# A change to a kernel

A Trainium2 kernel in Tile. Each change is traced through the code before it is run; then its result is given, and at the end why.

## The inputs

From the reference program:

~~~python
kernel_name = 'mk_gnn_resnorm_d1_gnn_r8_f15b8b'
def setup_inputs(seed: int=0):
    np.random.seed(seed)
    _w = jnp.asarray
    def _rec_inputs():
        import jax
        import jax.numpy as jnp
        _gk = jax.random.key(seed)
        x = -0.0002117 + 1 * jax.random.normal(jax.random.fold_in(_gk, 1), (6250, 256), jnp.float32)
        src = jax.random.randint(jax.random.fold_in(_gk, 2), (100000,), 0, 6250, jnp.int32)
        dst = jnp.minimum((6250 * jax.random.uniform(jax.random.fold_in(_gk, 3), (100000,)) ** 2.0).astype(jnp.int32), 49999)
        _o = jnp.argsort(dst, stable=True)
        src = src[_o]
        dst = dst[_o]
        return (x, src, dst)
    x, src, dst = _rec_inputs()
    def _L0_gnn_setup():
        import jax, jax.numpy as jnp
        import numpy as np
        N_NODES = 12500
        N_EDGES = 200000
        NFEAT, NHID, NCLASS = (256, 512, 256)
        def _init_params(key):
            ks = jax.random.split(key, 8)
            s = 0.02
            p = {'W1a': jax.random.normal(ks[0], (NFEAT, NHID), jnp.float32) * s, 'b1a': jnp.zeros((NHID,), jnp.float32), 'W1b': jax.random.normal(ks[1], (NHID, NHID), jnp.float32) * s, 'b1b': jnp.zeros((NHID,), jnp.float32), 'W2a': jax.random.normal(ks[2], (NHID, NHID), jnp.float32) * s, 'b2a': jnp.zeros((NHID,), jnp.float32), 'W2b': jax.random.normal(ks[3], (NHID, NCLASS), jnp.float32) * s, 'b2b': jnp.zeros((NCLASS,), jnp.float32), 'eps1': jnp.zeros((), jnp.float32), 'eps2': jnp.zeros((), jnp.float32)}
            return p
        def _gin_agg(h, src, dst, eps, n_nodes):
            agg = jax.ops.segment_sum(h[src], dst, num_segments=n_nodes)
            return (1.0 + eps) * h + agg
        key = jax.random.key(seed)
        kx, ke, kp = jax.random.split(key, 3)
        x = jax.random.normal(kx, (N_NODES, NFEAT), jnp.float32)
        edge_index = jax.random.randint(ke, (2, N_EDGES), 0, N_NODES, jnp.int64)
        inp = {'x': x, 'edge_index': edge_index}
        inp.update(_init_params(kp))
        return inp
    _L0_gnn_all = _L0_gnn_setup()
    _L0_gnn_in = {k: v for k, v in _L0_gnn_all.items() if k in ('W1a', 'b1a', 'W1b', 'b1b', 'W2a', 'b2a', 'W2b', 'b2b', 'eps1', 'eps2')}
    del _L0_gnn_all
    return {'x': x, 'src': src, 'dst': dst, 'L0_gnn_W1a': _L0_gnn_in['W1a'], 'L0_gnn_b1a': _L0_gnn_in['b1a'], 'L0_gnn_W1b': _L0_gnn_in['W1b'], 'L0_gnn_b1b': _L0_gnn_in['b1b'], 'L0_gnn_W2a': _L0_gnn_in['W2a'], 'L0_gnn_b2a': _L0_gnn_in['b2a'], 'L0_gnn_W2b': _L0_gnn_in['W2b'], 'L0_gnn_b2b': _L0_gnn_in['b2b'], 'L0_gnn_eps1': _L0_gnn_in['eps1'], 'L0_gnn_eps2': _L0_gnn_in['eps2']}
~~~

## The kernel

This version passes the check below. Parts that the changes do not touch are left out, as marked.

~~~python
import math
from contextlib import ExitStack
import concourse.bass as bass
import concourse.tile as tile
from concourse import mybir
from concourse.masks import make_identity
from concourse._compat import with_exitstack
F32 = mybir.dt.float32
I32 = mybir.dt.int32
AF = mybir.ActivationFunctionType
ALU = mybir.AluOpType
AX = mybir.AxisListType
P = 128
EPS_LN = 1e-5
GRP = 6
AHEAD = 20
HEAVY = 4
W = 10
RANGE = 4
PACE = 1.1
TILES = 4
SIGMAS = 6.5
NACC = 4
GGRP = 4
GAHEAD = 6
BLK = 512
def deviation(e, E):
    return SIGMAS * math.sqrt(max(e, 1) * max(1.0 - e / E, 0.0)) + 24
def counted(N, E):
    def node(e):
        return N * min((e + deviation(e, E)) / E, 1.0) ** 2
    def span(e, n):
        per = E * E / (2.0 * N * e)
        root = (SIGMAS + math.sqrt(SIGMAS * SIGMAS + 4 * n)) / 2
        return root * root / per + 2
    total = pairs = 0
    while node((total + GRP) * P) < HEAVY * P and span((total + GRP) * P, P) <= W:
        total += GRP
    while pairs + 2 <= total and span((pairs + 2) * P, 2 * P) <= W:
        pairs += 2
    return total, pairs
def places(N, E):
    step = GRP * P
    groups = -(-E // step)
    def node(e, side):
        return N * min(max((e + side * deviation(e, E)) / E, 0.0), 1.0) ** 2
    lo = [int(node(step * g, -1)) // P for g in range(groups)]
    hi = [min(int(node(step * g, 1)), N - 1) // P + 1 for g in range(groups)]
    return lo, hi
@with_exitstack
def tile_gin_residual_layernorm(
    ctx: ExitStack,
    tc: tile.TileContext,
    x: bass.AP,
# ... lines 55 to 67 left out
):
    nc = tc.nc
    N, D = x.shape
    E = src.shape[0]
    H = w1a.shape[1]
    KD, KH = D // P, H // P
    NT = -(-N // P)
    NCH = -(-E // P)
    lo, hi = places(N, E)
    NG = len(lo)
    NC, NC2 = counted(N, E)
    G0 = NC // GRP
    NCP = NG * GRP
    KM = max(h - l for l, h in zip(lo, hi)) + 1
    PAD = N
    ROWS = -(-(N + 1 + P) // P) * P
    const = ctx.enter_context(tc.tile_pool(name="const", bufs=1))
    dram = ctx.enter_context(tc.tile_pool(name="dram", bufs=1, space=bass.MemoryType.DRAM))
    h1 = dram.tile([N, H], F32, name="h1")
    srcs = const.tile([P, NCP], I32, name="srcs")
    dsti = const.tile([P, NCP], I32, name="dsti")
    dstf = const.tile([P, NCP], F32, name="dstf")
    slot = const.tile([P, NCP], F32, name="slot")
    nc.gpsimd.memset(srcs, 0)
    nc.gpsimd.memset(dsti, 0)
    ident = const.tile([P, P], F32, name="ident")
    make_identity(nc, ident)
    iota = const.tile([P, P], F32, name="iota")
    nc.gpsimd.iota(iota, pattern=[[1, P]], base=0, channel_multiplier=0,
                   allow_small_or_imprecise_dtypes=True)
    part = const.tile([P, 1], F32, name="part")
    nc.gpsimd.iota(part, pattern=[[0, 1]], base=0, channel_multiplier=1,
                   allow_small_or_imprecise_dtypes=True)
    first = const.tile([P, P], F32, name="first")
    nc.vector.memset(first, 0.0)
    nc.vector.memset(first[0:1, :], 1.0)
    ones = const.tile([P, 1], F32, name="ones")
    nc.vector.memset(ones, 1.0)
    lowest = const.tile([P, NG], F32, name="lowest")
    highest = const.tile([P, NG], F32, name="highest")
# ... lines 108 to 115 left out
    mask = const.tile([P, KM, NG], F32, name="mask")
    flag = const.tile([1, 1], I32, name="flag")
    near = const.tile([P, NC], F32, name="near")
    start = const.tile([1, NC], I32, name="start")
    with tc.tile_pool(name="prep", bufs=2) as prep, tc.tile_pool(
        name="prepp", bufs=2, space=bass.MemoryType.PSUM
    ) as prepp:
        full = E // P
        rest = E - full * P
        for a, to in ((dst, dsti), (src, srcs)):
            for c0 in range(0, NCH, P):
                m = min(P, NCH - c0)
                raw = prep.tile([P, P], I32, tag="raw", name="raw", bufs=4)
# ... lines 129 to 142 left out
                rawf = prep.tile([P, P], F32, tag="rawf", name="rawf", bufs=4)
                nc.vector.tensor_copy(rawf[:m], raw[:m])
                tp = prepp.tile([P, P], F32, tag="tp", name="tp")
# ... lines 146 to 148 left out
        sloti = prep.tile([P, NCP], I32, tag="sloti", name="sloti", bufs=1)
# ... lines 150 to 155 left out
        bp = prepp.tile([P, NG], F32, tag="bp", name="bp", bufs=1)
# ... lines 157 to 159 left out
        base = prep.tile([P, NG], F32, tag="base", name="base", bufs=1)
        nc.vector.tensor_copy(base, bp)
        basei = prep.tile([P, NG], I32, tag="basei", name="basei", bufs=1)
        nc.vector.tensor_copy(basei, base)
        tb = prep.tile([P, NG], I32, tag="tb", name="tb", bufs=1)
        nc.vector.tensor_scalar(tb, basei, 7, None, op0=ALU.arith_shift_right)
        wb = prep.tile([P, NG], I32, tag="wb", name="wb", bufs=1)
        nc.vector.tensor_scalar(wb, basei, P - 1, None, op0=ALU.bitwise_and)
        own = prep.tile([P, NG], F32, tag="own", name="own", bufs=1)
        nc.vector.scalar_tensor_tensor(own, wb, part, tb, op0=ALU.is_gt, op1=ALU.add)
# ... lines 170 to 172 left out
        diff = prep.tile([P, NG, GRP], F32, tag="diff", name="diff", bufs=1)
# ... lines 174 to 182 left out
        bad = prep.tile([P, 7], F32, tag="bad", name="bad", bufs=1)
        worst = prep.tile([P, 7], F32, tag="worst", name="worst", bufs=1)
        nc.vector.tensor_reduce(worst[:, 0:1], flat, axis=AX.X, op=ALU.max)
        nc.vector.tensor_reduce(worst[:, 1:2], flat, axis=AX.X, op=ALU.min)
        room = prep.tile([P, 2, NG], F32, tag="room", name="room", bufs=1)
# ... lines 188 to 192 left out
        cp = prepp.tile([P, NC], F32, tag="cp", name="cp", bufs=1)
# ... lines 194 to 206 left out
        nc.vector.tensor_reduce(worst[:, 6:7], dstf[:, :NC], axis=AX.X, op=ALU.max)
        nc.vector.tensor_scalar(bad[:, 4:5], worst[:, 4:5], float(W - 1), None, op0=ALU.is_gt)
        nc.vector.tensor_scalar(bad[:, 5:6], worst[:, 5:6], 0.0, None, op0=ALU.is_lt)
        nc.vector.tensor_scalar(
            bad[:, 6:7], worst[:, 6:7], float(HEAVY * P - 1), None, op0=ALU.is_gt
        )
        fp = prepp.tile([1, 7], F32, tag="fp", name="fp", bufs=1)
        nc.tensor.matmul(fp, ones, bad, start=True, stop=True)
        fsum = prep.tile([1, 1], F32, tag="fsum", name="fsum", bufs=1)
        nc.vector.tensor_reduce(fsum, fp, axis=AX.X, op=ALU.add)
        nc.vector.tensor_copy(flag, fsum)
    e1 = const.tile([P, 2], F32, name="e1")
    nc.scalar.dma_start(e1[:, 0:1], eps1.partition_broadcast(P))
    nc.scalar.dma_start(e1[:, 1:2], eps2.partition_broadcast(P))
    nc.vector.tensor_scalar(e1, e1, 1.0, None, op0=ALU.add)
    def weight(w, kk, width, name):
        t = const.tile([P, kk, width], F32, name=name)
        nc.scalar.dma_start(t, w.rearrange("(k p) f -> p k f", p=P))
        return t
    w1a_s = weight(w1a, KD, H, "w1a_s")
    w1b_s = weight(w1b, KH, H, "w1b_s")
    w2a_s = weight(w2a, KH, H, "w2a_s")
    w2b_s = weight(w2b, KH, D, "w2b_s")
    b1a_s = const.tile([P, KH], F32, name="b1a_s")
    b2a_s = const.tile([P, KH], F32, name="b2a_s")
    with nc.allow_non_contiguous_dma(reason="biases, one value per partition"):
        nc.scalar.dma_start(b1a_s, b1a.rearrange("(k p) -> p k", p=P))
        nc.scalar.dma_start(b2a_s, b2a.rearrange("(k p) -> p k", p=P))
    b1b_s = const.tile([P, H], F32, name="b1b_s")
    b2b_s = const.tile([P, D], F32, name="b2b_s")
    nc.scalar.dma_start(b1b_s, b1b.partition_broadcast(P))
    nc.scalar.dma_start(b2b_s, b2b.partition_broadcast(P))
    lneps = const.tile([P, 1], F32, name="lneps")
    nc.vector.memset(lneps, EPS_LN)
    def rows(t):
        return min(P, N - t * P)
    def norm(pool, y, m, r):
        st = pool.tile([P, 6], F32, tag="st", name="st", bufs=3)
        nc.vector.bn_stats(st[:m], y[:m])
        mv = pool.tile([P, 2], F32, tag="mv", name="mv", bufs=3)
        nc.vector.bn_aggr(mv[:m], st[:m])
        sd = pool.tile([P, 1], F32, tag="sd", name="sd", bufs=3)
        nc.scalar.activation(sd[:m], mv[:m, 1:2], AF.Sqrt, bias=lneps[:m])
        rs = pool.tile([P, 1], F32, tag="rs", name="rs", bufs=3)
        nc.vector.reciprocal(rs[:m], sd[:m])
        o = pool.tile([P, D], F32, tag="o", name="o", bufs=3)
        nc.vector.tensor_scalar(
            o[:m], y[:m], mv[:m, 0:1], rs[:m], op0=ALU.subtract, op1=ALU.mult
        )
        nc.sync.dma_start(out[r : r + m, :], o[:m])
    def ordered(ctx):
        psum = ctx.enter_context(tc.tile_pool(name="psum", bufs=2, space=bass.MemoryType.PSUM))
        odram = ctx.enter_context(
            tc.tile_pool(name="odram", bufs=1, space=bass.MemoryType.DRAM)
        )
        ctx.enter_context(tc.manual_schedule())
        iop = psum.tile([P, P], F32, tag="iop", name="iop", bufs=1)
        nc.vector.tensor_copy(iop, iota)
        order = list(range(G0, NG))
        chunks = [c for g in order for c in range(g * GRP, min((g + 1) * GRP, NCH))]
        NGC = len(chunks)
        place = {c: i for i, c in enumerate(chunks)}
        first_use, last_use = {}, {}
        for k, g in enumerate(order):
            for t in range(lo[g], min(hi[g], NT - 1) + 1):
                first_use.setdefault(t, k)
                last_use[t] = k
        heavy = list(range(HEAVY))
        apart = [t for t in heavy if t not in last_use]
        ts = sorted(last_use, key=last_use.get)
        tail = [t for t in ts if last_use[t] == len(order) - 1]
        ts = [t for t in ts if t not in tail]
        blocks = [sorted(apart)] if apart else []
        blocks += [sorted(ts[i : i + TILES]) for i in range(0, len(ts), TILES)]
        blocks.append(sorted(tail))
        ranges = [range(k, min(k + RANGE, NT)) for k in range(0, NT, RANGE)]
        counts = odram.tile([len(ranges), HEAVY, P, RANGE * P], F32, name="counts")
        def layer(number, ctx, table, width, scale, wa, ba, wb, wide, finish):
            kk = width // P
            edge = ctx.enter_context(tc.tile_pool(name=f"edge{number}", bufs=3))
            dense = ctx.enter_context(tc.tile_pool(name=f"dense{number}", bufs=2))
            acc = {}
            gathered = {}
            sels = {}
            left = {t: (len(ranges) if t < HEAVY else 0) for t in range(NT)}
            def seed(t):
                m = rows(t)
                a = edge.tile([P, width], F32, tag="acc", name="acc", bufs=16)
                if m < P:
                    nc.vector.memset(a, 0.0)
                nc.sync.dma_start(a[:m], table[t * P : t * P + m, :])
                nc.scalar.activation(a[:m], a[:m], AF.Copy, scale=scale[:m])
                acc[t] = a
            def gather(i):
                if i >= NGC:
                    return
                c = chunks[i]
                g = edge.tile([P, width], F32, tag="g", name="g", bufs=AHEAD + 2)
                nc.gpsimd.indirect_dma_start(
                    out=g, out_offset=None, in_=table,
                    in_offset=bass.IndirectOffsetOnAxis(ap=srcs[:, c : c + 1], axis=0),
                )
                gathered[c] = g
            def select(g):
                c0 = g * GRP
                n = min(GRP, NCH - c0)
                sel = edge.tile([P, GRP, P], F32, tag="sel", name="sel", bufs=4)
                nc.vector.tensor_tensor(
                    sel[:, :n, :], iop.unsqueeze(1).to_broadcast([P, n, P]),
                    slot[:, c0 : c0 + n].unsqueeze(2).to_broadcast([P, n, P]), op=ALU.is_equal,
                )
                sels[g] = sel
            def block(ts):
                nb = sum(rows(t) for t in ts)
                zt = dense.tile([P, kk, TILES * P], F32, tag="zt", name="zt")
                for i, t in enumerate(ts):
                    m = rows(t)
                    pt = psum.tile([P, kk, P], F32, tag="mm", name="pt", bufs=4)
                    a = acc.pop(t)
                    for k in range(kk):
                        nc.tensor.transpose(
                            pt[:, k, :m], a[:m, k * P : (k + 1) * P], ident[:m, :m]
                        )
                    nc.scalar.copy(zt[:, :, i * P : i * P + m], pt[:, :, :m])
                    yield 0.11 * kk
                ht = dense.tile([P, KH, TILES * P], F32, tag="ht", name="ht")
                for f in range(KH):
                    ph = psum.tile([P, TILES * P], F32, tag="mm", name="ph", bufs=4)
                    for k in range(kk):
                        nc.tensor.matmul(
                            ph[:, :nb], wa[:, k, f * P : (f + 1) * P], zt[:, k, :nb],
                            start=(k == 0), stop=(k == kk - 1),
                        )
                    nc.scalar.activation(ht[:, f, :nb], ph[:, :nb], AF.Relu, bias=ba[:, f : f + 1])
                    yield 0.00167 * kk * nb
                for i, t in enumerate(ts):
                    m = rows(t)
                    po = psum.tile([P, wide], F32, tag="mm", name="po", bufs=4)
                    for f in range(KH):
                        nc.tensor.matmul(
                            po[:m], ht[:, f, i * P : i * P + m], wb[:, f, :],
                            start=(f == 0), stop=(f == KH - 1),
                        )
                    finish(dense, t, m, po)
                    yield 0.00167 * KH * wide
            def products(table_of):
                for r, ks in enumerate(ranges):
                    n = len(ks)
                    xr = dense.tile([P, RANGE, width], F32, tag="xr", name="xr")
                    whole = min(n, N // P - ks[0])
                    if whole:
                        nc.sync.dma_start(
                            xr[:, :whole, :],
                            table[ks[0] * P : (ks[0] + whole) * P, :].rearrange(
                                "(k p) d -> p k d", p=P
                            ),
                        )
                    if whole < n:
                        k = ks[-1]
                        nc.sync.dma_start(xr[: rows(k), whole, :], table[k * P : N, :])
                    for t in heavy:
                        cf = dense.tile([P, RANGE, P], F32, tag="cf", name="cf", bufs=3)
                        table_of(cf, r, ks, t)
                        pm = psum.tile([P, width], F32, tag="pm", name="pm", bufs=3)
                        for i, k in enumerate(ks):
                            m = rows(k)
                            nc.tensor.matmul(
                                pm, cf[:m, i, :], xr[:m, i, :], start=(i == 0), stop=(i == n - 1)
                            )
                        nc.vector.tensor_tensor(acc[t], pm, acc[t], op=ALU.add)
                        left[t] -= 1
                        yield 0.00167 * n * width
            def load_counts(cf, r, ks, t):
                nc.sync.dma_start(
                    cf[:, : len(ks), :].rearrange("p k j -> p (k j)"),
                    counts[r, t, :, : len(ks) * P],
                )
            def counting():
                room = HEAVY * P + W
                at = edge.tile([P, NT, room], mybir.dt.uint16, tag="at", name="at", bufs=1)
                for k in range(0, NT, 7):
                    nc.vector.memset(at[:, k : k + 7, :], 0)
                    yield 1.0
                F16 = mybir.dt.float16
                wide = edge.tile([P, NT * W], F16, tag="wide", name="wide", bufs=1)
                nc.gpsimd.iota(wide, pattern=[[1, NT * W]], base=0, channel_multiplier=0,
                               allow_small_or_imprecise_dtypes=True)
                si = edge.tile([P, NC], I32, tag="si", name="si", bufs=2)
                nc.vector.tensor_scalar(si, srcs[:, :NC], P - 1, None, op0=ALU.bitwise_and)
                low = edge.tile([P, NC], F32, tag="low", name="low", bufs=1)
                nc.vector.tensor_copy(low, si)
                si = edge.tile([P, NC], I32, tag="si", name="si", bufs=2)
                nc.vector.tensor_scalar(si, srcs[:, :NC], 7, None, op0=ALU.arith_shift_right)
                place = edge.tile([P, NC], F32, tag="place", name="place", bufs=1)
                nc.vector.tensor_copy(place, si)
                nc.vector.scalar_tensor_tensor(
                    place, place, float(W), near, op0=ALU.mult, op1=ALU.add
                )
                yield 3.0
                todo = [(c, 2) for c in range(0, NC2, 2)] + [(c, 1) for c in range(NC2, NC)]
                ready = []
                sums = []
                def make(c, n):
                    pair = []
                    for i in range(c, c + n):
                        a = edge.tile([P, P], F16, tag="ca", name="ca", bufs=6)
                        nc.vector.tensor_scalar(
                            a, wide[:, :P], low[:, i : i + 1], None, op0=ALU.is_equal
                        )
                        b = edge.tile([P, NT * W], F16, tag="cb", name="cb", bufs=6)
                        nc.vector.tensor_scalar(
                            b, wide, place[:, i : i + 1], None, op0=ALU.is_equal
                        )
                        pair.append((a, b))
                    ready.append((c, pair))
                def add():
                    c, pc = sums.pop(0)
                    v = nc.values_load(
                        start[0:1, c : c + 1], engines=[mybir.EngineType.DVE],
                        min_val=0, max_val=HEAVY * P - 1,
                        skip_runtime_bounds_check_because="this path is taken only if destinations"
                        " of counted edges lie below HEAVY * P",
                    )
                    to = at[:, :, bass.ds(v, W)]
                    nc.vector.tensor_tensor(
                        to, pc.rearrange("p (k w) -> p k w", w=W), to, op=ALU.add
                    )
                make(*todo.pop(0))
                while ready:
                    if todo:
                        make(*todo.pop(0))
                    c, pair = ready.pop(0)
                    pc = psum.tile([P, NT * W], F32, tag="mm", name="pc", bufs=4)
                    for i, (a, b) in enumerate(pair):
                        nc.tensor.matmul(pc, a, b, start=(i == 0), stop=(i == len(pair) - 1))
                    if sums:
                        add()
                    sums.append((c, pc))
                    yield 0.5 * len(pair)
                add()
                def convert(cf, r, ks, t):
                    n = len(ks)
                    nc.scalar.copy(
                        cf[:, :n, :], at[:, ks[0] : ks[0] + n, t * P : (t + 1) * P]
                    )
                    nc.sync.dma_start(
                        counts[r, t, :, : n * P], cf[:, :n, :].rearrange("p k j -> p (k j)")
                    )
                yield from products(convert)
            todo = []
            credit = 0.0
            def pump(amount):
                nonlocal credit
                credit = min(credit + amount, 2.5)
                while todo and credit > 0:
                    try:
                        credit -= next(todo[0])
                    except StopIteration:
                        todo.pop(0)
            unseeded = sorted((t for t in first_use if t >= HEAVY), key=first_use.get)
            waiting = list(blocks)
            for i in range(min(AHEAD, NGC)):
                gather(i)
            for t in heavy:
                seed(t)
            select(order[0])
            select(order[1])
            work = 0.00167 * N * (kk + wide / P) * KH + 0.11 * kk * NT + 0.00167 * HEAVY * NT * width
            if number == 1:
                work += 3.0 + 0.5 * NC
            rate = PACE * work / NGC
            aside = counting() if number == 1 else products(load_counts)
            todo.append(aside)
            for k, g in enumerate(order):
                while unseeded and first_use[unseeded[0]] <= k + 3:
                    seed(unseeded.pop(0))
                if k + 2 < len(order):
                    select(order[k + 2])
                c0 = g * GRP
                cs = range(c0, min(c0 + GRP, NCH))
                pm = psum.tile([P, width], F32, tag="pm", name="pm", bufs=3)
                sel = sels.pop(g)
                for i, c in enumerate(cs):
                    gather(place[c] + AHEAD)
                    nc.tensor.matmul(
                        pm, sel[:, c - c0, :], gathered.pop(c),
                        start=(i == 0), stop=(i == len(cs) - 1),
                    )
                    if i < len(cs) - 1:
                        pump(rate)
                for t in range(lo[g], min(hi[g], NT - 1) + 1):
                    nc.vector.scalar_tensor_tensor(
                        acc[t], pm, mask[:, t - lo[g], g : g + 1], acc[t],
                        op0=ALU.mult, op1=ALU.add,
                    )
                for b in list(waiting):
                    if all(last_use.get(t, -1) <= k and not left[t] for t in b):
                        todo.insert(len(todo) - (aside in todo), block(b))
                        waiting.remove(b)
                pump(rate)
            while todo or waiting:
                pump(1.0)
                for b in list(waiting):
                    if not any(left[t] for t in b):
                        todo.append(block(b))
                        waiting.remove(b)
        def finish1(dense, t, m, po):
            y = dense.tile([P, H], F32, tag="h1t", name="h1t")
            nc.vector.tensor_tensor(y[:m], po[:m], b1b_s[:m], op=ALU.add)
            h = dense.tile([P, H], F32, tag="h1r", name="h1r", bufs=3)
            nc.scalar.activation(h[:m], y[:m], AF.Relu)
            nc.scalar.dma_start(h1[t * P : t * P + m, :], h[:m])
        def finish2(dense, t, m, po):
            r = dense.tile([P, D], F32, tag="r", name="r", bufs=3)
            nc.sync.dma_start(r[:m], x[t * P : t * P + m, :])
            y = dense.tile([P, D], F32, tag="y", name="y", bufs=3)
            nc.vector.tensor_tensor(y[:m], po[:m], b2b_s[:m], op=ALU.add)
            nc.vector.tensor_tensor(y[:m], y[:m], r[:m], op=ALU.add)
            norm(dense, y, m, t * P)
        with ExitStack() as inner:
            layer(1, inner, x, D, e1[:, 0:1], w1a_s, b1a_s, w1b_s, H, finish1)
        with ExitStack() as inner:
            layer(2, inner, h1[:, :], H, e1[:, 1:2], w2a_s, b2a_s, w2b_s, D, finish2)
    def general(ctx):
        gdram = ctx.enter_context(
            tc.tile_pool(name="gdram", bufs=1, space=bass.MemoryType.DRAM)
        )
        edge = ctx.enter_context(tc.tile_pool(name="gedge", bufs=3))
        dense = ctx.enter_context(tc.tile_pool(name="gdense", bufs=2))
        psum = ctx.enter_context(tc.tile_pool(name="gpsum", bufs=2, space=bass.MemoryType.PSUM))
        acc1 = [gdram.tile([ROWS, D], F32, name=f"acc1_{k}") for k in range(NACC)]
        acc2 = [gdram.tile([ROWS, H], F32, name=f"acc2_{k}") for k in range(NACC)]
        before = edge.tile([P, P], F32, name="before", bufs=1)
# ... lines 540 to 544 left out
        spare = edge.tile([P, 1], F32, name="spare", bufs=1)
        nc.vector.tensor_scalar(spare, part, float(N + 1), None, op0=ALU.add)
        to = edge.tile([P, NCP], F32, name="to", bufs=1)
        nc.vector.tensor_scalar(to, dstf, float(PAD), None, op0=ALU.min)
        nc.gpsimd.affine_select(
            out=to[:, full:], in_=to[:, full:], pattern=[[-P, NCP - full]],
            compare_op=ALU.is_ge, fill=float(PAD), base=E - 1 - full * P, channel_multiplier=-1,
        )
        move = edge.tile([P, NCP], F32, name="move", bufs=1)
        nc.vector.tensor_scalar(move, to, -1.0, spare, op0=ALU.mult, op1=ALU.add)
        add_to = edge.tile([P, NCP], I32, name="add_to", bufs=1)
        zeros = edge.tile([P, 1600], F32, name="zeros", bufs=1)
        nc.vector.memset(zeros, 0.0)
        def zero(acc, width):
            flat = acc.rearrange("(p r) d -> p (r d)", p=P)
            total = ROWS // P * width
            for o in range(0, total, 1600):
                n = min(1600, total - o)
                nc.scalar.dma_start(flat[:, o : o + n], zeros[:, :n])
        def zero_spare(acc, width):
            n = ROWS - N
            for r in range(0, n, P):
                m = min(P, n - r)
                nc.scalar.dma_start(acc[N + r : N + r + m, :], zeros[:m, :width])
# ... lines 569 to 571 left out
        for t in range(NT):
            m = rows(t)
            r = dense.tile([P, D], F32, tag="r", name="r", bufs=3)
            nc.sync.dma_start(r[:m], x[t * P : t * P + m, :])
            s = dense.tile([P, D], F32, tag="seed1", name="seed1", bufs=3)
# ... lines 577 to 581 left out
        def aggregate(table, width, accs, find_rows):
            gathered = {}
            def gather(c):
                g = edge.tile([P, width], F32, tag="g", name="g", bufs=GAHEAD + 2)
                nc.gpsimd.indirect_dma_start(
                    out=g, out_offset=None, in_=table,
                    in_offset=bass.IndirectOffsetOnAxis(ap=srcs[:, c : c + 1], axis=0),
                )
                gathered[c] = g
            for c in range(min(GAHEAD, NCH)):
                gather(c)
            for c0 in range(0, NCH, GGRP):
                n = min(GGRP, NCH - c0)
                cs = slice(c0, c0 + n)
                pt = psum.tile([P, GGRP, P], F32, tag="pt", name="pt")
# ... lines 597 to 600 left out
                sel = edge.tile([P, GGRP, P], F32, tag="sel", name="sel")
# ... lines 602 to 605 left out
                if find_rows:
                    earlier = edge.tile([P, GGRP], F32, tag="earlier", name="earlier")
                    for i in range(n):
                        scr = edge.tile([P, P], F32, tag="scr", name="scr")
# ... lines 610 to 613 left out
                    off = edge.tile([P, GGRP], F32, tag="off", name="off")
# ... lines 615 to 618 left out
                for i in range(n):
# ... lines 620 to 622 left out
                    ps = psum.tile([P, width], F32, tag="pm", name="pm")
                    nc.tensor.matmul(ps, sel[:, i, :], gathered.pop(c), start=True, stop=True)
                    m = edge.tile([P, width], F32, tag="m", name="m", bufs=6)
# ... lines 626 to 631 left out
        def mlp(accs, width, wa, ba, wb, wide, finish):
            kk = width // P
            for n0 in range(0, N, BLK):
                nb = min(BLK, N - n0)
                zt = dense.tile([P, kk, BLK], F32, tag="zt", name="zt")
                for o in range(0, nb, P):
                    m = min(P, nb - o)
                    parts = []
                    for a in accs:
                        p = dense.tile([P, width], F32, tag="part", name="part", bufs=NACC + 2)
# ... lines 642 to 645 left out
                    pt = psum.tile([P, kk, P], F32, tag="pt", name="pt")
# ... lines 647 to 651 left out
                ht = dense.tile([P, KH, BLK], F32, tag="ht", name="ht")
                for f in range(KH):
                    ph = psum.tile([P, BLK], F32, tag="ph", name="ph")
# ... lines 655 to 660 left out
                for o in range(0, nb, P):
                    m = min(P, nb - o)
                    po = psum.tile([P, wide], F32, tag="po", name="po")
# ... lines 664 to 669 left out
        def finish1(r, m, po):
            t = dense.tile([P, H], F32, tag="h1t", name="h1t")
            nc.vector.tensor_tensor(t[:m], po[:m], b1b_s[:m], op=ALU.add)
            h = dense.tile([P, H], F32, tag="h1r", name="h1r")
            nc.scalar.activation(h[:m], t[:m], AF.Relu)
            nc.scalar.dma_start(h1[r : r + m, :], h[:m])
            s = dense.tile([P, H], F32, tag="seed2", name="seed2")
            nc.vector.tensor_scalar(s[:m], h[:m], e1[:m, 1:2], None, op0=ALU.mult)
            nc.scalar.dma_start(acc2[0][r : r + m, :], s[:m])
        def finish2(r, m, po):
            res = dense.tile([P, D], F32, tag="r", name="r", bufs=3)
            nc.sync.dma_start(res[:m], x[r : r + m, :])
            y = dense.tile([P, D], F32, tag="y", name="y", bufs=3)
            nc.vector.tensor_tensor(y[:m], po[:m], b2b_s[:m], op=ALU.add)
            nc.vector.tensor_tensor(y[:m], y[:m], res[:m], op=ALU.add)
            norm(dense, y, m, r)
# ... lines 686 to 696 left out
_INS = ['x', 'src', 'dst', 'L0_gnn_W1a', 'L0_gnn_b1a', 'L0_gnn_W1b', 'L0_gnn_b1b', 'L0_gnn_W2a',
        'L0_gnn_b2a', 'L0_gnn_W2b', 'L0_gnn_b2b', 'L0_gnn_eps1', 'L0_gnn_eps2']
_OUTS = [((6250, 256), 'float32')]
def kernel(**inputs):
# ... lines 701 to 707 left out
    for name in _INS:
        a = _np.ascontiguousarray(inputs[name])
        arrays[f"in_{name}_dram"] = a
        args.append(nc.dram_tensor(f"in_{name}_dram", a.shape, _mybir.dt.from_np(a.dtype), kind="ExternalInput").ap())
    for i, (shape, dtype) in enumerate(_OUTS):
        dt = _mybir.dt.from_np(_np.dtype(dtype))
        args.append(nc.dram_tensor(f"out_{i}_dram", shape, dt, kind="ExternalOutput").ap())
# ... lines 715 to 720 left out
~~~

## The check

Each version is built for the chip and then run in the instruction-level simulator with its race detector on. The run must end, and the outputs must be finite and agree with the reference within bounds. A version can fail by a data race, a semaphore race, a deadlock, NaN or inf, wrong values, a read of memory that it has not written, or a refusal by the build. The simulator fills memory that was never written with NaN and refuses most reads of bytes that still belong to an earlier tile. Tile gives a tile its slot at its first write; tiles of one tag take their slots in the order in which the code first writes them, while other ready work may be reordered; a deadlock over slots is found when the kernel is built.

## Change 1, to the kernel above

~~~diff
--- before.py
+++ after.py
@@ -39,6 +39,9 @@
     while pairs + 2 <= total and span((pairs + 2) * P, 2 * P) <= W:
         pairs += 2
     return total, pairs
+def settled(N, E, chunk):
+    e = chunk * P
+    return int(N * max((e - deviation(e, E)) / E, 0.0) ** 2)
 def places(N, E):
     step = GRP * P
     groups = -(-E // step)
@@ -236,8 +239,6 @@
     b2b_s = const.tile([P, D], F32, name="b2b_s")
     nc.scalar.dma_start(b1b_s, b1b.partition_broadcast(P))
     nc.scalar.dma_start(b2b_s, b2b.partition_broadcast(P))
-    lneps = const.tile([P, 1], F32, name="lneps")
-    nc.vector.memset(lneps, EPS_LN)
     def rows(t):
         return min(P, N - t * P)
     def norm(pool, y, m, r):
@@ -245,10 +246,10 @@
         nc.vector.bn_stats(st[:m], y[:m])
         mv = pool.tile([P, 2], F32, tag="mv", name="mv", bufs=3)
         nc.vector.bn_aggr(mv[:m], st[:m])
-        sd = pool.tile([P, 1], F32, tag="sd", name="sd", bufs=3)
-        nc.scalar.activation(sd[:m], mv[:m, 1:2], AF.Sqrt, bias=lneps[:m])
         rs = pool.tile([P, 1], F32, tag="rs", name="rs", bufs=3)
-        nc.vector.reciprocal(rs[:m], sd[:m])
+        nc.vector.tensor_scalar(
+            rs[:m], mv[:m, 1:2], EPS_LN, -0.5, op0=ALU.add, op1=ALU.pow
+        )
         o = pool.tile([P, D], F32, tag="o", name="o", bufs=3)
         nc.vector.tensor_scalar(
             o[:m], y[:m], mv[:m, 0:1], rs[:m], op0=ALU.subtract, op1=ALU.mult
@@ -281,7 +282,7 @@
         blocks.append(sorted(tail))
         ranges = [range(k, min(k + RANGE, NT)) for k in range(0, NT, RANGE)]
         counts = odram.tile([len(ranges), HEAVY, P, RANGE * P], F32, name="counts")
-        def layer(number, ctx, table, width, scale, wa, ba, wb, wide, finish):
+        def layer(number, ctx, table, width, scale, wa, ba, wb, wide, prepare, finish):
             kk = width // P
             edge = ctx.enter_context(tc.tile_pool(name=f"edge{number}", bufs=3))
             dense = ctx.enter_context(tc.tile_pool(name=f"dense{number}", bufs=2))
@@ -291,7 +292,7 @@
             left = {t: (len(ranges) if t < HEAVY else 0) for t in range(NT)}
             def seed(t):
                 m = rows(t)
-                a = edge.tile([P, width], F32, tag="acc", name="acc", bufs=16)
+                a = edge.tile([P, width], F32, tag="acc", name="acc", bufs=14)
                 if m < P:
                     nc.vector.memset(a, 0.0)
                 nc.sync.dma_start(a[:m], table[t * P : t * P + m, :])
@@ -318,6 +319,7 @@
                 sels[g] = sel
             def block(ts):
                 nb = sum(rows(t) for t in ts)
+                early = prepare(dense, ts)
                 zt = dense.tile([P, kk, TILES * P], F32, tag="zt", name="zt")
                 for i, t in enumerate(ts):
                     m = rows(t)
@@ -347,35 +349,48 @@
                             po[:m], ht[:, f, i * P : i * P + m], wb[:, f, :],
                             start=(f == 0), stop=(f == KH - 1),
                         )
-                    finish(dense, t, m, po)
+                    finish(dense, t, m, po, early)
                     yield 0.00167 * KH * wide
-            def products(table_of):
-                for r, ks in enumerate(ranges):
+            def products(turns, table_of):
+                loaded = {}
+                factors = []
+                def load(i):
+                    r, t = turns[i]
+                    ks = ranges[r]
                     n = len(ks)
-                    xr = dense.tile([P, RANGE, width], F32, tag="xr", name="xr")
-                    whole = min(n, N // P - ks[0])
-                    if whole:
-                        nc.sync.dma_start(
-                            xr[:, :whole, :],
-                            table[ks[0] * P : (ks[0] + whole) * P, :].rearrange(
-                                "(k p) d -> p k d", p=P
-                            ),
-                        )
-                    if whole < n:
-                        k = ks[-1]
-                        nc.sync.dma_start(xr[: rows(k), whole, :], table[k * P : N, :])
-                    for t in heavy:
-                        cf = dense.tile([P, RANGE, P], F32, tag="cf", name="cf", bufs=3)
-                        table_of(cf, r, ks, t)
-                        pm = psum.tile([P, width], F32, tag="pm", name="pm", bufs=3)
-                        for i, k in enumerate(ks):
-                            m = rows(k)
-                            nc.tensor.matmul(
-                                pm, cf[:m, i, :], xr[:m, i, :], start=(i == 0), stop=(i == n - 1)
+                    if (i == 0 or turns[i - 1][0] != r):
+                        xr = dense.tile([P, RANGE, width], F32, tag="xr", name="xr", bufs=4 - number)
+                        whole = min(n, N // P - ks[0])
+                        if whole:
+                            nc.sync.dma_start(
+                                xr[:, :whole, :],
+                                table[ks[0] * P : (ks[0] + whole) * P, :].rearrange(
+                                    "(k p) d -> p k d", p=P
+                                ),
                             )
-                        nc.vector.tensor_tensor(acc[t], pm, acc[t], op=ALU.add)
-                        left[t] -= 1
-                        yield 0.00167 * n * width
+                        if whole < n:
+                            k = ks[-1]
+                            nc.sync.dma_start(xr[: rows(k), whole, :], table[k * P : N, :])
+                        loaded[0] = xr
+                    cf = dense.tile([P, RANGE, P], F32, tag="cf", name="cf", bufs=4)
+                    table_of(cf, r, ks, t)
+                    factors.append((loaded[0], cf))
+                load(0)
+                for i, (r, t) in enumerate(turns):
+                    if i + 1 < len(turns):
+                        load(i + 1)
+                    xr, cf = factors.pop(0)
+                    ks = ranges[r]
+                    pm = psum.tile([P, width], F32, tag="pm", name="pm", bufs=3)
+                    for j, k in enumerate(ks):
+                        m = rows(k)
+                        nc.tensor.matmul(
+                            pm, cf[:m, j, :], xr[:m, j, :],
+                            start=(j == 0), stop=(j == len(ks) - 1),
+                        )
+                    nc.vector.tensor_tensor(acc[t], pm, acc[t], op=ALU.add)
+                    left[t] -= 1
+                    yield 0.00167 * len(ks) * width
             def load_counts(cf, r, ks, t):
                 nc.sync.dma_start(
                     cf[:, : len(ks), :].rearrange("p k j -> p (k j)"),
@@ -404,6 +419,12 @@
                 )
                 yield 3.0
                 todo = [(c, 2) for c in range(0, NC2, 2)] + [(c, 1) for c in range(NC2, NC)]
+                end = {}
+                for t in heavy:
+                    end[t] = next(
+                        (i for i, (c, n) in enumerate(todo)
+                         if settled(N, E, c + n) >= (t + 1) * P), len(todo) - 1
+                    )
                 ready = []
                 sums = []
                 def make(c, n):
@@ -431,8 +452,15 @@
                     nc.vector.tensor_tensor(
                         to, pc.rearrange("p (k w) -> p k w", w=W), to, op=ALU.add
                     )
-                make(*todo.pop(0))
-                while ready:
+                def convert(cf, r, ks, t):
+                    n = len(ks)
+                    nc.scalar.copy(
+                        cf[:, :n, :], at[:, ks[0] : ks[0] + n, t * P : (t + 1) * P]
+                    )
+                    nc.sync.dma_start(
+                        counts[r, t, :, : n * P], cf[:, :n, :].rearrange("p k j -> p (k j)")
+                    )
+                def step():
                     if todo:
                         make(*todo.pop(0))
                     c, pair = ready.pop(0)
@@ -442,17 +470,27 @@
                     if sums:
                         add()
                     sums.append((c, pc))
-                    yield 0.5 * len(pair)
-                add()
-                def convert(cf, r, ks, t):
-                    n = len(ks)
-                    nc.scalar.copy(
-                        cf[:, :n, :], at[:, ks[0] : ks[0] + n, t * P : (t + 1) * P]
-                    )
-                    nc.sync.dma_start(
-                        counts[r, t, :, : n * P], cf[:, :n, :].rearrange("p k j -> p (k j)")
-                    )
-                yield from products(convert)
+                total = len(todo)
+                make(*todo.pop(0))
+                steps = 0
+                product = iter(())
+                for t in heavy:
+                    n = end[t] + 1 - steps
+                    for i in range(n):
+                        step()
+                        steps += 1
+                        yield 0.5 + 0.2 * (steps < end[0])
+                        for _ in range((i + 1) * len(ranges) // n - i * len(ranges) // n):
+                            yield next(product, 0.0)
+                    yield from product
+                    if steps == total:
+                        while sums:
+                            add()
+                    else:
+                        step()
+                        steps += 1
+                    product = products([(r, t) for r in range(len(ranges))], convert)
+                yield from product
             todo = []
             credit = 0.0
             def pump(amount):
@@ -473,11 +511,18 @@
             select(order[1])
             work = 0.00167 * N * (kk + wide / P) * KH + 0.11 * kk * NT + 0.00167 * HEAVY * NT * width
             if number == 1:
-                work += 3.0 + 0.5 * NC
+                work += 10.0 + 0.5 * (NC2 / 2 + NC - NC2)
             rate = PACE * work / NGC
-            aside = counting() if number == 1 else products(load_counts)
+            by_range = [(r, t) for r in range(len(ranges)) for t in heavy]
+            aside = counting() if number == 1 else products(by_range, load_counts)
             todo.append(aside)
+            if number == 2:
+                for _ in range(4):
+                    pump(2.5)
             for k, g in enumerate(order):
+                if k == len(order) - 1:
+                    while todo:
+                        pump(1.0)
                 while unseeded and first_use[unseeded[0]] <= k + 3:
                     seed(unseeded.pop(0))
                 if k + 2 < len(order):
@@ -500,7 +545,7 @@
                         op0=ALU.mult, op1=ALU.add,
                     )
                 for b in list(waiting):
-                    if all(last_use.get(t, -1) <= k and not left[t] for t in b):
+                    if all(last_use.get(t, -1) < k and not left[t] for t in b):
                         todo.insert(len(todo) - (aside in todo), block(b))
                         waiting.remove(b)
                 pump(rate)
@@ -510,23 +555,30 @@
                     if not any(left[t] for t in b):
                         todo.append(block(b))
                         waiting.remove(b)
-        def finish1(dense, t, m, po):
+        def prepare1(dense, ts):
+            return None
+        def finish1(dense, t, m, po, early):
             y = dense.tile([P, H], F32, tag="h1t", name="h1t")
             nc.vector.tensor_tensor(y[:m], po[:m], b1b_s[:m], op=ALU.add)
-            h = dense.tile([P, H], F32, tag="h1r", name="h1r", bufs=3)
+            h = dense.tile([P, H], F32, tag="h1r", name="h1r")
             nc.scalar.activation(h[:m], y[:m], AF.Relu)
             nc.scalar.dma_start(h1[t * P : t * P + m, :], h[:m])
-        def finish2(dense, t, m, po):
-            r = dense.tile([P, D], F32, tag="r", name="r", bufs=3)
-            nc.sync.dma_start(r[:m], x[t * P : t * P + m, :])
+        def prepare2(dense, ts):
+            rs = {}
+            for t in ts:
+                rs[t] = dense.tile([P, D], F32, tag="r", name="r", bufs=2 * TILES)
+                nc.sync.dma_start(rs[t][: rows(t)], x[t * P : t * P + rows(t), :])
+            return rs
+        def finish2(dense, t, m, po, early):
+            r = early[t]
             y = dense.tile([P, D], F32, tag="y", name="y", bufs=3)
             nc.vector.tensor_tensor(y[:m], po[:m], b2b_s[:m], op=ALU.add)
             nc.vector.tensor_tensor(y[:m], y[:m], r[:m], op=ALU.add)
             norm(dense, y, m, t * P)
         with ExitStack() as inner:
-            layer(1, inner, x, D, e1[:, 0:1], w1a_s, b1a_s, w1b_s, H, finish1)
+            layer(1, inner, x, D, e1[:, 0:1], w1a_s, b1a_s, w1b_s, H, prepare1, finish1)
         with ExitStack() as inner:
-            layer(2, inner, h1[:, :], H, e1[:, 1:2], w2a_s, b2a_s, w2b_s, D, finish2)
+            layer(2, inner, h1[:, :], H, e1[:, 1:2], w2a_s, b2a_s, w2b_s, D, prepare2, finish2)
     def general(ctx):
         gdram = ctx.enter_context(
             tc.tile_pool(name="gdram", bufs=1, space=bass.MemoryType.DRAM)
~~~

### Trace

1. The diff, in order.
- `settled` is new host arithmetic.
- `norm` drops `lneps` and `sd`; `rs` comes from a VectorE add and pow.
- Tag `acc` goes from 16 to 14 slots. `block` calls `prepare`; `finish` takes `early`.
- `products` takes `turns` and loads one turn ahead. `xr` has 3 slots in layer 1 and 2 in layer 2; `cf` has 4.
- `counting` gets `end`, `step` and products between counting steps. `work` changes.
- Layer 2 pumps before its loop; the last group drains `todo`. A block needs `last_use < k`, formerly `<= k`.
- `h1r` has 2 slots; `r` has 8 and moves to `prepare2`.

2. Sizes: N=6250, E=100000, NT=49, NCH=782, NG=131. In `counted`, e=27648 gives e+dev=28591, below 28622, and the span is 9.8. So NC=216 and G0=36. Pairs stop at NC2=130. `todo` holds 65 pairs and 86 singles, 151 items. NGC=566, `ranges` has 13 entries.

3. `norm`: `op0=ALU.add, op1=ALU.pow` with immediates gives (var+1e-5)^-0.5. `mv` is written by `bn_aggr` first, and `rs` is [P,1] in SBUF. Nothing printed still names `lneps`. Values agree.

4. Does a product read columns of `at` that later adds change? `settled` reaches 128 at chunk 118 (i=58), 256 at chunk 165 (i=99), 384 at chunk 201 (i=135), and never 512, so the last is i=150. After the loop for t=0, `steps` is 59 and one sum is pending. The extra `step()` runs `add()` on that sum, and `products` for t=0 first executes afterwards. Later windows start at a destination at or above the settled bound, so they lie right of column (t+1)*P. For t=3, `steps == total` drains `sums`. Loop trips are 59, 40, 35, 14, plus three extra steps: 151, one per item. That is consistent.

5. `products`: turn i loads i+1 and pops i. At r=12, ks[0]=48, `whole`=0, and `xr[:106, 0, :]` is written and read with m=106. In layer 2 the third `xr` replaces one whose matmuls were issued in earlier turns. At most two `cf` are live out of 4. `loaded[0]` is set at i=0. These tags close.

6. `prepare2` writes `r` under `early[t]` before `finish2` reads it. Two blocks of four fit 8 slots, and blocks run one at a time from `todo[0]`. The read comes from `x`, an input. Closed.

7. SBUF in layer 1 is near the limit. Pools: acc 14336, g 22528, sel 12288, at 51168, wide 992, si 1728, low and place 1728, ca 1536, cb 5952, xr 12288, zt 8192, ht 16384, cf 8192, h1t and h1r 8192: 165504 bytes. Constants: four index tables 12672, weights 24576, biases 3136, mask (KM=4) 2112, and about 4480 for the rest: about 46976. The total is about 212480, against about 208 KiB by the Trainium skill's SBUF page. It fits by a few hundred bytes, with a few constant lines left out, so the space is not certain.

8. Do 14 `acc` slots suffice, now that a block also waits one group longer? A slot is released only after `acc.pop(t)` and its transposes. `seed` runs under `first_use[unseeded[0]] <= k + 3`, and heavy tiles 0 to 3 are seeded before the loop.
- `lo[36]` is 445//128 = 3, so `apart` is [0,1,2] and the blocks start [3..6], [7..10], [11..14].
- Tile 14: at group 66, e=50688, dev=1052, node=1673, and 1673//128+1=14. At group 65 node is 1623, giving 13. So `first_use[14]` is k=30, and it is seeded at the start of k=27.
- By then tiles 0 to 14 have been seeded: 15 tiles.

9. Has any block released something by the start of k=27?
- Block [7..10]: at group 63, e-dev=47333, node=1400, 1400//128=10, so `last_use[10]`=27. With `last_use.get(t, -1) < k` it enters `todo` at the end of k=28.
- Blocks [0,1,2] and [3..6] wait on `left`. `work` = 345.1+10+75.5 = 430.6, rate = 0.837, six pumps a group, so 27 groups pump about 135.6. `left[2]` reaches zero when the product of t=2 ends. That costs 7 memset yields, 3.0, 148 loop yields at 0.5 (74), 57*0.2 (11.4) and three products of 20.95: about 158. That is more than 135.6, and `left[3]` comes later.
- So no `acc.pop` has run. The fifteenth `acc` is first written while 14 are held. Under the old count of 16 it had a slot.

10. Can the wait be satisfied later? The seed's `nc.sync.dma_start(a[:m], ...)` needs a slot of tiles 0 to 13.
- Tile 0 is freed by transposes after the remaining counting products. Their `xr` loads go on the same sync queue, behind the seed. The Trainium skill's DMA page says semaphore waits happen on the issuing sequencer before dispatch, so those loads never leave.
- Tile 7 is freed by transposes written at the end of k=28 or later. The aside is already at products by then (step 60 costs about 51), so product matmuls ahead of them on TensorE need `xr` loads behind the blocked DMA.
- `manual_schedule()` keeps the written order, so no reordering is there to move the release ahead.
The wait closes a cycle.

11. Remaining places: in layer 2 the four early pumps use seeded heavy accumulators and `counts` written in layer 1. The last-group drain empties only `todo`, and blocks there have all tiles complete. Neither adds a fault. `add` keeps two `pc` live within tag `mm`.

12. Ranking: the slot cycle on `acc` at k=27 of layer 1 follows from printed constants and does not depend on data. The space total is close but appears to fit. Expected: the build finds a deadlock over `acc` slots.

Verdict before the run: it deadlocks (chance of passing: 14 in 100).

### Result

The version deadlocked.

~~~text
DeadlockException: Deadlock detected!
Tile acc_3544 (needed by I-3545, InstDMACopy from kernel.py::298) is waiting for a slot of tag 'acc' (without tag= or offset=, a tile's tag is its name) of pool 'edge1' (bufs=14); all of that tag's slots are held by acc_1168, acc_1607, acc_2118, acc_2413, acc_2736, acc_3032, acc_3328, acc_472, acc_475, acc_478, acc_481, acc_488, acc_491, acc_603.
Tile g_3617 (needed by I-3620, InstDMACopy from kernel.py::306) is waiting for a slot of tag 'g' (without tag= or offset=, a tile's tag is its name) of pool 'edge1' (bufs=22); all of that tag's slots are held by g_3259, g_3264, g_3289, g_3304, g_3320, g_3334, g_3359, g_3385, g_3390, g_3395, g_3420, g_3454, g_3485, g_3490, g_3505, g_3521, g_3526, g_3550, g_3566, g_3571, g_3597, g_3602.
If the tiles on a line above must be live at the same time, raise bufs= for their tag or give some of them another tag.
  line 767, in kernel: with _tile.TileContext(nc) as tc:
~~~

## Trying a fix

Steps 8 to 10 found this fault. `acc_3544` is tile 14, the fifteenth accumulator, seeded at k=27, and the 14 listed holders are tiles 0 to 13. At least 15 slots are needed; 16 need 2048 bytes in layer 1, which the third `xr` slot yields.

~~~diff
--- before.py
+++ after.py
@@ -293,5 +293,5 @@
             def seed(t):
                 m = rows(t)
-                a = edge.tile([P, width], F32, tag="acc", name="acc", bufs=14)
+                a = edge.tile([P, width], F32, tag="acc", name="acc", bufs=16)
                 if m < P:
                     nc.vector.memset(a, 0.0)
@@ -360,5 +360,5 @@
                     n = len(ks)
                     if (i == 0 or turns[i - 1][0] != r):
-                        xr = dense.tile([P, RANGE, width], F32, tag="xr", name="xr", bufs=4 - number)
+                        xr = dense.tile([P, RANGE, width], F32, tag="xr", name="xr", bufs=2)
                         whole = min(n, N // P - ks[0])
                         if whole:
~~~

Tile 14 gets a slot. Block [7..10] is then released before tile 15 is seeded at k=30, so 15 looks like the peak in both layers. One turn of lookahead keeps two `xr` live, and two slots hold them. Layer 1 pools come to 163456 bytes, as in the passing kernel; layer 2 stays below that. The remaining risk is a hidden second fault in the interleaved products, or a miscounted later backlog of blocks. Chance of passing: 84 in 100.

The patched version was refused by the build.

~~~text
DOES NOT COMPILE: (TensorScalarPtr: I-9073)Source Kernel "kernel:"File "kernel.py",line 250 [INTERNAL_ERROR] [NCC_IXCG864] ISA check failed
 6# 0x0000561CB376759B in bin/walrus_driver
[cut]
~~~

### A second try, on top of the first

The first fault is gone: the build scheduled every `acc` tile and went on to code generation, where a second fault that the deadlock had hidden shows. The message, cut after its first frames, says that instruction I-9073, a `TensorScalarPtr` from line 250, fails the ISA check. Counted from the hunk header `+246`, the lines are `bn_stats`, `mv`, `bn_aggr`, `rs`, and at 250 the new `nc.vector.tensor_scalar(` with `op0=ALU.add, op1=ALU.pow`. The other `tensor_scalar` in `norm`, unchanged, passed before, so the pow form is what the check refuses; the field at fault is not named. Step 3 judged only its values. A repair has to form the same reciprocal root from accepted instructions. The earlier `AF.Sqrt` with bias `lneps`, followed by `reciprocal`, is proven and serves both paths.

~~~diff
--- before.py
+++ after.py
@@ -240,4 +240,6 @@
     nc.scalar.dma_start(b1b_s, b1b.partition_broadcast(P))
     nc.scalar.dma_start(b2b_s, b2b.partition_broadcast(P))
+    lneps = const.tile([P, 1], F32, name="lneps")
+    nc.vector.memset(lneps, EPS_LN)
     def rows(t):
         return min(P, N - t * P)
@@ -247,8 +249,8 @@
         mv = pool.tile([P, 2], F32, tag="mv", name="mv", bufs=3)
         nc.vector.bn_aggr(mv[:m], st[:m])
+        sd = pool.tile([P, 1], F32, tag="sd", name="sd", bufs=3)
+        nc.scalar.activation(sd[:m], mv[:m, 1:2], AF.Sqrt, bias=lneps[:m])
         rs = pool.tile([P, 1], F32, tag="rs", name="rs", bufs=3)
-        nc.vector.tensor_scalar(
-            rs[:m], mv[:m, 1:2], EPS_LN, -0.5, op0=ALU.add, op1=ALU.pow
-        )
+        nc.vector.reciprocal(rs[:m], sd[:m])
         o = pool.tile([P, D], F32, tag="o", name="o", bufs=3)
         nc.vector.tensor_scalar(
~~~

Both restored instructions, `lneps` and `sd` stand in the kernel that passes, so code generation should accept them. Constants and layer 1 pools return to the passing kernel's sizes, and three small `sd` slots fit in layer 2. Slots of `acc` are untouched. The other changed lines use instruction forms already present. What remains unproven is the run itself: the products interleaved with counting, and the values behind `settled`, which rest on its margin. Chance of passing: 88 in 100.

The patched version passed the check.

The last run confirms that `acc` with 16 slots and `xr` with 2 pass build and simulator, together with `AF.Sqrt` and `reciprocal`; the patched version was not run on a chip. It cures both faults. It gives up the cut to 14 slots, the third `xr` slot in layer 1 and the VectorE form of `norm`. That 15 slots would do was not tested, and neither edit of the first try ran alone. "Step 3 judged only its values" is inexact: it also placed `rs` in SBUF.

## Why change 1 failed

The first rule is that a tile waits until a slot of its tag is free. Under `manual_schedule()` the written order is kept, so the release must not depend on work that stands behind the waiting instruction in its engine's queue. Step 10 shows that here it does. Before the change 16 slots covered tiles 14 and 15, and block [7..10] could enter `todo` at the end of k=27 under `<= k`, ahead of tile 16's seed at k=32.

The second rule is the build's own: an instruction with well-defined values must also pass the ISA check at code generation. The message names the instruction, its line and the failed check but no field, so which part of the `add` and `pow` form it refuses is not shown. Before the change `norm` used a Sqrt activation and a reciprocal, which the check accepts.

On a chip. The build stops while the instructions are being ordered, so no program exists and nothing reaches a chip.

The trace in hindsight. Steps 8 to 10 decided the first fault, and their count holds: `first_use[14]` is k=30, `last_use[10]` is k=27, and about 135.6 units are pumped where about 158 are needed. Step 7 rested partly on an approximate count of the constants. Its exact margin is not shown by the runs. Step 3 weighed values and placement but not whether code generation accepts the `pow` form, so the trace named no second fault. The earlier products, which step 4 cleared, and the early pumps of layer 2, which step 11 cleared, ran in the patched version and passed.

To carry over. When a change cuts the slots of a tag and also delays the work that frees them, count the tiles first written before the first release in the written order, and compare that number with `bufs`. Where it is larger, see whether the release depends on work queued behind the waiting instruction. A deadlock can hide a refusal by code generation, so check each new instruction form as well.
